# A change to a kernel

A Trainium2 kernel in raw Bass. Each change is traced through the code before it is run; then its result is given, and at the end why.

## The inputs

The reference program's inputs, by name, type and shape:

~~~text
x: float32 [64, 128, 128]
ctx_512: float32 [64, 120, 64]
L0_xattn_Wq: float32 [128, 128]
L0_xattn_Wkv: float32 [256, 64]
L0_xattn_Wo: float32 [128, 128]
L0_ffn_Wr: float32 [8, 128]
L0_ffn_br: float32 [8]
L0_ffn_W1: float32 [8, 512, 128]
L0_ffn_b1: float32 [8, 512]
L0_ffn_W2: float32 [8, 128, 512]
L0_ffn_b2: float32 [8, 128]
L1_xattn_ln1_g: float32 [128]
L1_xattn_ln1_b: float32 [128]
L1_xattn_ln2_g: float32 [128]
L1_xattn_ln2_b: float32 [128]
L1_xattn_a1_wq: float32 [16, 128, 32]
L1_xattn_a1_wk: float32 [16, 128, 32]
L1_xattn_a1_wv: float32 [16, 128, 32]
L1_xattn_a1_li1_w: float32 [512, 128]
L1_xattn_a1_li1_b: float32 [128]
L1_xattn_a1_lnx_g: float32 [128]
L1_xattn_a1_lnx_b: float32 [128]
L1_xattn_a1_lny_g: float32 [128]
L1_xattn_a1_lny_b: float32 [128]
L1_xattn_a1_ln3_g: float32 [128]
L1_xattn_a1_ln3_b: float32 [128]
L1_xattn_a1_li2_w: float32 [128, 512]
L1_xattn_a1_li2_b: float32 [512]
L1_xattn_a1_li3_w: float32 [512, 128]
L1_xattn_a1_li3_b: float32 [128]
L1_xattn_a2_wq: float32 [16, 128, 32]
L1_xattn_a2_wk: float32 [16, 64, 32]
L1_xattn_a2_wv: float32 [16, 64, 32]
L1_xattn_a2_li1_w: float32 [512, 128]
L1_xattn_a2_li1_b: float32 [128]
L1_xattn_a2_lnx_g: float32 [128]
L1_xattn_a2_lnx_b: float32 [128]
L1_xattn_a2_lny_g: float32 [64]
L1_xattn_a2_lny_b: float32 [64]
L1_xattn_a2_ln3_g: float32 [128]
L1_xattn_a2_ln3_b: float32 [128]
L1_xattn_a2_li2_w: float32 [128, 512]
L1_xattn_a2_li2_b: float32 [512]
L1_xattn_a2_li3_w: float32 [512, 128]
L1_xattn_a2_li3_b: float32 [128]
L1_ffn_router_w: float32 [128, 64]
L1_ffn_w1: float32 [64, 128, 128]
L1_ffn_w2: float32 [64, 64, 128]
~~~

## The kernel

This version passes the check below. Parts that the changes do not touch are left out, as marked.

~~~python
import concourse.bass as bass
from concourse import mybir
from contextlib import ExitStack
F32 = mybir.dt.float32
BF16 = mybir.dt.bfloat16
I32 = mybir.dt.int32
U32 = mybir.dt.uint32
ALU = mybir.AluOpType
ACT = mybir.ActivationFunctionType
AX = mybir.AxisListType
P = 128
TOK = 128
CTX = 120
LAT = 64
HEADS = 16
NG = 4
D0 = 8
D1 = 32
E0, FF0 = 8, 512
# ... lines 20 to 22 left out
def positive(n):
    return not isinstance(n, int) or n > 0
class Unit:
    def __init__(self, base, i, per, r):
        self.base, self.i, self.per, self.r = base, i, per, r
# ... lines 28 to 31 left out
def build_program(nc, t, out, NB=64):
    NTOK = NB * TOK
# ... lines 34 to 38 left out
    xn0_d = nc.dram_tensor("xn0_d", (NTOK + P, P), F32).ap()
    y0_d = nc.dram_tensor("y0_d", (NTOK, P), F32).ap()
    list0_d = nc.dram_tensor("list0_d", (SLOTS0, 1), I32).ap()
# ... lines 42 to 46 left out
    with ctx:
        def sb(name, shape, dt=F32):
            return ctx.enter_context(nc.sbuf_tensor(name, shape, dt))
        def sem(name):
            return ctx.enter_context(nc.semaphore(name))
        xres = sb("xres", [P, NB, P])
# ... lines 53 to 60 left out
        cst = sb("cst", [P, CST_WIDTH])
        cst_i = sb("cst_i", [P, CSTI_WIDTH], I32)
        ident = cst[:, 0:128]
        ones32 = cst[:, 128:160]
        iota64 = cst[:, 160:224]
        slot0 = cst[:, 224:232]
        kmask = cst[:, 232:236]
# ... lines 68 to 73 stand in the diff
        ltri = sb("ltri", [P, P], BF16)
        onesb = sb("onesb", [P, P], BF16)
        zeros = sb("zeros", [P, P])
        wqT0 = sb("wqT0", [P, P])
        wkvT0 = sb("wkvT0", [LAT, 2 * P])
        woT0 = sb("woT0", [P, P])
        wrT0 = sb("wrT0", [P, E0])
        br0 = sb("br0", [P, E0])
        rw1 = sb("rw1", [P, E1])
        wq, wk, wv, li1, li2, li3 = ([sb(f"{n}{a}", [P, 512]) for a in (1, 2)]
# ... lines 84 to 86 left out
                                  for n in ("li1b", "li3b", "g_ln", "b_ln"))
        cols = sb("cols", [P, 2, 6])
# ... lines 89 to 100 stand in the diff
        oT = sb("oT", [P, 2, 512])
        zS = sb("zS", [P, P])
        zT = sb("zT", [P, P])
        cS = sb("cS", [CTX, LAT])
        yT = sb("yT", [P, P])
        cT = yT[0:LAT, 0:CTX]
        denT = sb("denT", [P, 512])
# ... lines 108 to 112 left out
        hT = shared[:, 512:1024]
# ... lines 114 to 120 left out
        z3T = sb("z3T", [P, P])
        xnS = sb("xnS", [P, 2, P])
        xnT = sb("xnT", [P, P])
        st_h, st_x, st_c, st_3, st_n = (sb(n, [P, 10]) for n in
                                        ("st_h", "st_x", "st_c", "st_3", "st_n"))
# ... lines 126 to 138 left out
        count0 = sb("count0", [P, E0])
        count1 = sb("count1", [P, E1])
        pos = sb("pos", [P, E1])
# ... lines 142 to 144 left out
        dest = sb("dest", [P, 2, 4], U32)
# ... lines 146 to 164 left out
        etile, stile, btile = (rS[0:1, at:at + TILES0] for at in (0, P, 2 * P))
        etile_i = sb("etile_i", [1, TILES0], I32)
        base_i = sb("base_i", [1, TILES0], I32)
# ... lines 168 to 175 stand in the diff
        cb = [vS[:, 0, :], vS[:, 1, :], oT[:, 0, :], oT[:, 1, :]]
        poS = pT[:, 0, :].rearrange("p (b d) -> p b d", d=P)
        poT = pT[:, 1, :].rearrange("p (b d) -> p b d", d=P)
        csum2 = prob
        acc = pTm[:, 0, :].rearrange("p (b d) -> p b d", d=P)
        acc2 = pTm[:, 1, :].rearrange("p (b d) -> p b d", d=P)
        outS = kT[:, :].rearrange("p (b d) -> p b d", d=P)
# ... lines 183 to 189 stand in the diff
        s_load0 = sem("s_load0")
# ... lines 191 to 193 left out
        s_made = sem("s_made")
# ... lines 195 to 212 stand in the diff
        s_val, s_oTb = sem("s_val"), sem("s_oTb")
        s_hvar, s_hrstd = sem("s_hvar"), sem("s_hrstd")
        s_xvar, s_xrstd = sem("s_xvar"), sem("s_xrstd")
        s_cvar, s_crstd = sem("s_cvar"), sem("s_crstd")
        s_z, s_c = sem("s_z"), sem("s_c")
        s_ht = sem("s_ht")
        s_zT = sem("s_zT")
        s_qps, s_kps, s_vps = sem("s_qps"), sem("s_kps"), sem("s_vps")
# ... lines 221 to 223 left out
        s_li1 = sem("s_li1")
        s_xo = sem("s_xo")
        s_3var, s_3rstd = sem("s_3var"), sem("s_3rstd")
        s_z3, s_z3t, s_z3T = sem("s_z3"), sem("s_z3t"), sem("s_z3T")
        s_li2, s_gelu, s_li3 = sem("s_li2"), sem("s_gelu"), sem("s_li3")
        s_ss = sem("s_ss")
        s_sum = sem("s_sum")
        s_nvar, s_nrstd = sem("s_nvar"), sem("s_nrstd")
        s_xn, s_xnt, s_xnT = sem("s_xn"), sem("s_xnt"), sem("s_xnT")
        s_lgps = sem("s_lgps")
        s_lg = sem("s_lg")
# ... lines 235 to 237 left out
        s_cum = sem("s_cum")
        s_pos = sem("s_pos")
        s_cumr = sem("s_cumr")
        s_dest = sem("s_dest")
        s_xnd = [sem("s_xnd_even"), sem("s_xnd_odd")]
        s_sc = [sem("s_sc_even"), sem("s_sc_odd")]
# ... lines 244 to 265 left out
        NINIT = -(-(SLOTS0 // P) // P) + 2
        class Work:
# ... lines 268 to 274 left out
            def n(self, each, k=0):
                return self.i * (self.per * each) + ((self.base + self.off) * each + k)
            def l(self, each, k=0):
                return self.i * (self.per * each) + (self.off * each + k)
            def b(self, each, k=0):
                return self.i * (2 * each) + (self.first * each + k)
            def gb(self, each, k=0):
                return self.i * (2 * each) + ((self.base + self.first) * each + k)
            def pair(self, each):
                return self.i * each + self.first // 2 * each
        NPAIR = NB // 2
        def pipeline_a(eng, half, before_loop=None):
# ... lines 287 to 291 left out
                before_loop()
# ... lines 293 to 299 stand in the diff
                q, rr = divmod(r, 4)
                a = rr % 2
                return Work(i, 4, r - 2, 2 * q + rr // 2 - 2 * a, a, NB)
            def fixed(p):
                def at(d):
                    q = p + d
                    if 2 <= q < 2 * NB - 2:
                        return seq(0, q + 2)
                    ends = {-2: (0, 0, 0), 0: (1, 1, 0), 2 * NB - 1: (2 * NB - 2, NB - 2, 1),
                            2 * NB + 1: (2 * NB - 1, NB - 1, 1)}
                    return Work(0, 4, *ends[q], NB) if q in ends else None
# ... lines 311 to 336 left out
        def _(sp):
# ... lines 338 to 362 left out
            def start_lists():
                sp.wait_ge(s_const, 48)
                sp.wait_ge(s_made, 2)
                rows = SLOTS0 // P
# ... lines 367 to 372 left out
                sp.dma_start(xn0_d[NTOK:NTOK + P, :], zeros[:, :]).then_inc(s_init, 16)
# ... lines 374 to 381 left out
            def store_xn(v, dst):
                sp.wait_ge(s_xn, v.gb(1, 1))
# ... lines 384 to 409 stand in the diff
            sp.wait_ge(s_map, 1)
            def tile_ids(i, k, more):
                at = sp.value_load(base_i[0:1, bass.ds(i * RING + k, 1)], min_val=0,
# ... lines 413 to 416 left out
                sp.dma_start(ids[:, k:k + 1], list0_d[bass.ds(at, P), :]).then_inc(s_ids[k], 16)
# ... lines 418 to 469 left out
            for k in range(RC):
                sp.wait_ge(s_out[k], 16 * (NB // RC))
            sp.wait_ge(s_c0, 16 * n_c)
            for s in range(2):
                sp.wait_ge(s_xnd[s], 16 * NB)
# ... lines 475 to 543 stand in the diff
            def router_counts(v, b, n):
                pe.wait_ge(s_mask, v.gb(1, 1))
                mm(b[:, 0:n], ltri[:, :], mask_b[:, 0:n], start=True, stop=True)
                mm(b[:, n:2 * n], onesb[:, :], mask_b[:, 0:n], start=True, stop=True)\
                    .then_inc(s_cum, 1)
# ... lines 549 to 617 stand in the diff
            def tokens_in(u, q):
                k, i = u.r % RING, u.i + u.r // RING
                pe.wait_ge(s_g[k], u.base * 2 + i * 16 + 16)
                if positive(n := u.count(1, -1)):
                    pe.wait_ge(s_gT, n)
                tr(bank[q][:, 0:P], xg[:, k, :], ident).then_inc(s_gt, 1)
# ... lines 624 to 683 left out
            def denominators(t):
                pe.wait_ge(s_pexp, t.l(2, 2))
                for g in range(NG):
                    last = mm(dbank[32 * g:32 * g + 32, :], ones32[0:t.T, :], pTb[0:t.T, g, :],
                              start=True, stop=True)
                last.then_inc(s_den, 1)
# ... lines 690 to 701 left out
            def score_columns(u):
                s, T = u.slot, u.T
                pe.wait_ge(s_nmT, u.l(1, 1))
                for c in range(4):
                    for g in range(NG):
                        r = slice(32 * g, 32 * g + 32)
                        mm(core[0:T, g, c * P:(c + 1) * P], kT2[r, s, c * T:(c + 1) * T],
                           qT[r, s, c * P:(c + 1) * P], start=(c == 0), stop=False,
                           skip_group_check=True)
                    for g in range(NG):
                        r = slice(32 * g, 32 * g + 32)
                        last = mm(core[0:T, g, c * P:(c + 1) * P], pick[r, c, 0:T], nmT[r, :],
                                  start=False, stop=(c == 3), skip_group_check=True)
                last.then_inc(s_scoreT, 1)
            def half_b(at):
# ... lines 717 to 724 left out
                if t4 and t4.a:
                    pe.wait_ge(s_xn, t4.gb(1, 1))
                    tr(m0[:, 256:384], xnS[:, t4.bs, :], ident).then_inc(s_xnt, 1)
                if h:
                    if h.a:
                        pe.wait_ge(s_c, h.gb(1, 1))
                    pe.wait_ge(s_z, h.n(1, 1))
                    last = tr(m0[:, 0:P], zS[:, :], ident)
                    if h.a:
                        last = tr(m0[0:LAT, P:P + CTX], cS[:, :], ident[0:CTX, 0:CTX])
                    last.then_inc(s_ht, 1)
                if t:
# ... lines 737 to 742 stand in the diff
                    pe.wait_ge(s_zT, h.n(1, 1))
# ... lines 744 to 757 stand in the diff
                    project(h, dbank, wk[h.a][0:h.rk, :], y[:, :], h.T, s_kps)
                if t2:
                    pe.wait_ge(s_z3, t2.l(1, 1))
# ... lines 761 to 766 stand in the diff
                    project(h, obank, wq[h.a], zT[:, :], TOK, s_qps)
                if t2:
                    if t3:
                        pe.wait_ge(s_sum, t3.l(1, 1))
                    pe.wait_ge(s_z3T, t2.l(1, 1))
# ... lines 772 to 849 left out
                    step_c(i, k)
# ... lines 851 to 911 stand in the diff
                if positive(n := u.count(1, -1)):
                    act.wait_ge(s_yps, n)
                af(h0T[:, q, :], bank[4 + q][:, :], ACT.Relu).then_inc(s_hT, 1)
            ring_rounds(act, TILES0, lambda i, k, more: relu(Unit(0, i, RING, k), k % 2),
                        lambda last: None)
            def inputs_b(h):
                act.wait_ge(s_ht, h.n(1, 1))
                if positive(n := h.l(1, 0)):
                    act.wait_ge(s_vps, n)
                if h.a:
                    af(cT[:, :], m0[0:LAT, P:P + CTX], ACT.Identity,
                       bias=cols[0:LAT, 1, 3:4], scale=cols[0:LAT, 1, 2:3])
                else:
                    af(yT[:, :], m0[:, 0:P], ACT.Identity, bias=cols[:, 0, 3:4], scale=cols[:, 0, 2:3])
                af(zT[:, :], m0[:, 0:P], ACT.Identity, bias=cols[:, h.a, 1:2], scale=cols[:, h.a, 0:1])\
                    .then_inc(s_zT, 1)
            def half_b(at):
                u, t2, t4, t5, h = at(0), at(-2), at(-4), at(-5), at(1)
                if t4 and t4.a:
                    act.wait_ge(s_xnt, t4.gb(1, 1))
                if h:
                    inputs_b(h)
                if t4 and t4.a:
                    af(xnT[:, :], m0[:, 256:384], ACT.Copy).then_inc(s_xnT, 1)
# ... lines 936 to 941 stand in the diff
                        act.wait_ge(s_val, n)
# ... lines 943 to 955 stand in the diff
                    af(e4[:, :], v8[:, 0:TOPK], ACT.Exp, bias=nv0[:, :]).then_inc(s_el, 1)
                if h:
                    act.wait_ge(s_qps, h.n(1, 1))
                    af(qT[:, h.slot, :], obank[:, :], ACT.Copy).then_inc(s_q, 1)
                if t2:
                    act.wait_ge(s_li2, t2.l(1, 1))
                    for c in range(4):
                        last = af(hT[:, c * P:(c + 1) * P], m1[:, c * P:(c + 1) * P], ACT.Gelu,
                                  bias=b2c[t2.a][:, c:c + 1])
                    last.then_inc(s_gelu, 1)
# ... lines 966 to 1007 left out
        def _(pool):
            g_ = nc.gpsimd
            def rstd(st, rows=P, a=1.0, c=EPS):
                g_.tensor_scalar(st[0:rows, 8:9], st[0:rows, 7:8], a, c, ALU.mult, ALU.add)
                pool.drain()
                return g_.tensor_tensor(st[0:rows, 9:10], st[0:rows, 8:9], neghalf[0:rows, :], ALU.pow)
            def normalise(dst, src, st, rows=P):
                return g_.tensor_scalar(dst, src, st[0:rows, 6:7], st[0:rows, 9:10],
# ... lines 1016 to 1038 stand in the diff
                if positive(n := u.count(1, 1 - RING)):
                    pool.wait_ge(s_gt, n)
                    pool.nop(nofuse=True)
                g_.indirect_dma_start(out=xg[:, k, :], out_offset=None, in_=src,
                                      in_offset=bass.IndirectOffsetOnAxis(
# ... lines 1044 to 1059 left out
                def after(last):
                    for k in range(RING - LAG, RING):
                        scatter(Unit(base, last, RING, k), k, dst, idx)
# ... lines 1063 to 1163 left out
        def _(dve):
            v_ = nc.vector
            def after():
                dve.drain()
            def copy(o, i):
                return v_.tensor_copy(o, i)
            def norm_stats(st, src, done, rows=P):
                v_.bn_stats(st[0:rows, 0:6], src)
                after()
                v_.bn_aggr(st[0:rows, 6:8], st[0:rows, 0:6]).then_inc(done, 1)
# ... lines 1174 to 1224 stand in the diff
                copy(pay_i[:, s, :, 0], cst_i[:, 258 + 4 * s:262 + 4 * s])
            dve.wait_ge(s_load0, 16 * 6)
# ... lines 1227 to 1248 stand in the diff
                v_.max(out=v8[:, :], in_=lg[:, 0:E0])
                after()
                v_.max_index(i8[:, :], v8[:, :], lg[:, 0:E0])
                after()
                copy(i8f[:, 0:1], i8[:, 0:1])
                after()
                v_.tensor_scalar(mask_f[:, 0:E0], iota64[:, 0:E0], i8f[:, 0:1], None, ALU.is_equal)
                v_.tensor_scalar(mask_b[:, 0:E0], iota64[:, 0:E0], i8f[:, 0:1], None, ALU.is_equal)\
                    .then_inc(s_mask, 1)
# ... lines 1258 to 1266 stand in the diff
                v_.tensor_tensor(pos[:, 0:E0], posw[:, 0:E0], mask_f[:, 0:E0], ALU.mult)
                after()
                v_.tensor_reduce(dest_f[:, 0:1], pos[:, 0:E0], AX.X, ALU.add)
                after()
                if positive(n := v.pair(16)):
# ... lines 1272 to 1314 stand in the diff
            after()
# ... lines 1316 to 1331 left out
            v_.tensor_scalar(stile[:, :], etile[:, :], float(NTOK), None, ALU.mult)
# ... lines 1333 to 1340 stand in the diff
            dve.wait_ge(s_ffnw, 64)
# ... lines 1342 to 1344 left out
            def tokens_T(u, q):
# ... lines 1346 to 1348 left out
                copy(xgT[:, q, :], bank[q][:, 0:P]).then_inc(s_gT, 1)
# ... lines 1350 to 1566 left out
            def step_c(i, k):
# ... lines 1568 to 1570 left out
                v_.tensor_tensor(acc[:, k, :],
                                 xres[:, bass.ds(i * RC + k, 1), :].rearrange("p o d -> p (o d)"),
                                 bank[2 + q][:, 0:P], ALU.add).then_inc(s_acc, 1)
# ... lines 1574 to 1581 left out
                step_c(0, k)
# ... lines 1583 to 1589 stand in the diff
    c = np.zeros((P, CST_WIDTH), np.float32)
# ... lines 1591 to 1595 left out
    c[:, 232:236] = (p[:, None] // D0) % 4 == np.arange(4)
    c[:, 236] = -0.5
# ... lines 1598 to 1603 stand in the diff
    for s in range(2):
# ... lines 1605 to 1608 left out
def layouts(np, a):
    c = np.ascontiguousarray
    o = {"x": a["x"], "ctx": a["ctx_512"]}
    NB = a["x"].shape[0]
# ... lines 1613 to 1649 left out
    NB = a["x"].shape[0]
# ... lines 1651 to 1657 left out
~~~

## The check

Each version is built for the chip and then run in the instruction-level simulator with its race detector on. The run must end, and the outputs must be finite and agree with the reference within bounds. A version can fail by a data race, a semaphore race, a deadlock, NaN or inf, wrong values, a read of memory that it has not written, or a refusal by the build. The simulator fills memory that was never written with NaN and refuses most reads of bytes that still belong to an earlier tile.

## Change 1, to the kernel above

~~~diff
--- before.py
+++ after.py
@@ -68,6 +68,7 @@
         neghalf = cst[:, 236:237]
         tilenum = cst[0:1, 238:238 + TILES0]
         pick = cst[:, 318:830].rearrange("p (c t) -> p c t", c=4)
+        dimcol = cst[:, 830:958].rearrange("p (g m) -> p g m", g=NG)
         padlist0 = cst_i[:, 0:128]
         padlist1 = cst_i[:, 128:256]
         tokid = cst_i[:, 256:258]
@@ -89,12 +90,11 @@
         qT = sb("qT", [P, 2, 512])
         kT = sb("kT", [P, 512])
         kbd = sb("kbd", [P, NG, 512])
-        vS = sb("vS", [P, 2, 512])
-        nmax = sb("nmax", [P, 2, 4])
+        v_all = sb("vS", [P, 1024 + 32])
+        vS = v_all[:, 0:1024].rearrange("p (a w) -> p a w", a=2)
         prob = sb("prob", [P, 2, 512])
         pT = sb("pT", [P, 2, 512])
         pTm = sb("pTm", [P, 2, 512])
-        den = sb("den", [P, 2, HEADS])
         rd = sb("rd", [P, HEADS])
         rdx = sb("rdx", [P, 512])
         rS = sb("rS", [P, 512])
@@ -168,8 +168,8 @@
         kT2 = pTm
         pTb = kbd
         pTmb = (prob, pT)
-        nm = padlist0.bitcast(F32)
-        nmT = padlist1.bitcast(F32)
+        nm = rdx[:, 0:P]
+        nmT = rdx[:, P:2 * P]
         list1 = kbd[:, 0, 0:2 * (E1 + 4)].rearrange("p (e c) -> p e c", c=2)
         list1_i = list1.bitcast(I32)
         y127 = kbd[0:E1, 1, 0:P]
@@ -183,7 +183,6 @@
         core = ctx.enter_context(nc.psum_tensor("core", [P, 4, 512], F32))
         bank = [core[:, i, :] for i in range(4)]
         bank += [ctx.enter_context(nc.psum_tensor(f"bank{i}", [P, 512], F32)) for i in range(4, 8)]
-        sbank, tbank = bank[0:2], bank[2:4]
         obank, dbank = bank[4], bank[5]
         m0, m1 = bank[6], bank[7]
         s_const = sem("s_const")
@@ -195,18 +194,11 @@
         s_init = sem("s_init")
         s_c0 = sem("s_c0")
         s_q, s_k, s_v = sem("s_q"), sem("s_k"), sem("s_v")
-        s_kd = [sem(f"s_kd{g}") for g in range(NG)]
-        s_s = sem("s_s")
-        s_max = sem("s_max")
-        s_exp = sem("s_exp")
-        s_tr = sem("s_tr")
-        s_pt = [sem("s_pt_even"), sem("s_pt_odd")]
-        s_ptm = sem("s_ptm")
-        s_pv = sem("s_pv")
-        s_rd = sem("s_rd")
-        s_r = sem("s_r")
-        s_rs = sem("s_rs")
+        s_ascore, s_anm, s_anmt, s_anmT = sem("s_ascore"), sem("s_anm"), sem("s_anmt"), sem("s_anmT")
+        s_acols, s_aexp = sem("s_acols"), sem("s_aexp")
+        s_aden, s_adenT, s_aval = sem("s_aden"), sem("s_adenT"), sem("s_aval")
         s_oT = sem("s_oT")
+        s_res = sem("s_res")
         s_score, s_nm, s_nmt, s_nmT = sem("s_score"), sem("s_nm"), sem("s_nmt"), sem("s_nmT")
         s_scoreT, s_pexp, s_pmask = sem("s_scoreT"), sem("s_pexp"), sem("s_pmask")
         s_den, s_denT = sem("s_den"), sem("s_denT")
@@ -293,7 +285,7 @@
             with eng.Fori(3, NPAIR - 2) as i:
                 for r in range(2):
                     half(lambda d: Work(i, 2, r + d, r + d, 0, 0))
-            for p in range(NB - 4, NB + 4):
+            for p in range(NB - 4, NB + 5):
                 half(fixed(p))
         def pipeline_b(eng, half):
             def seq(i, r):
@@ -384,26 +376,13 @@
                 sp.nop(nofuse=True)
                 sp.dma_start(dst[bass.ds(v.batch * P, P), :], xnS[:, v.bs, :])\
                     .then_inc(s_xnd[v.bs], 16)
-            def spread_keys(h):
-                w = 4 * h.T
-                for g in range(NG):
-                    if g == 0:
-                        sp.wait_ge(s_k, h.n(1, 1))
-                        sp.nop(nofuse=True)
-                    if positive(n := h.n(4, g - 3)):
-                        sp.wait_ge(s_s, n)
-                        sp.nop(nofuse=True)
-                    rows = slice(32 * g, 32 * g + 32)
-                    sp.dma_start(kbd[rows, g, 0:w], kT[rows, 0:w]).then_inc(s_kd[g], 16)
             def half_a(at):
-                if at(1):
-                    spread_keys(at(1))
                 if at(0) and isinstance(at(0).i, int) and at(0).off < 4:
                     (start_lists, load_rest, load_layer1, load_experts0)[at(0).off]()
                 if at(0):
                     sp.dma_start(c_rows[at(0).batch], zeros4).then_inc(s_c0, 16)
-                if at(-2):
-                    store_xn(at(-2), xn0_d)
+                if at(-3):
+                    store_xn(at(-3), xn0_d)
             pipeline_a(sp, half_a)
             for s in range(2):
                 sp.wait_ge(s_sc[s], 16 * (NB // 2))
@@ -475,69 +454,6 @@
         @block.tensor
         def _(pe):
             mm, tr = nc.tensor.matmul, nc.tensor.transpose
-            def scores(u, g):
-                s, T = u.slot, u.T
-                if g == 0:
-                    pe.wait_ge(s_q, u.n(1, 1))
-                pe.wait_ge(s_kd[g], u.n(16, 16))
-                if positive(n := u.n(4, g - 1)):
-                    pe.wait_ge(s_exp, n)
-                o = sbank[g % 2]
-                if u.base == 0:
-                    last = mm(o[:, 0:4 * T], qT[:, s, 0:P], kbd[:, g, 0:4 * T],
-                              start=True, stop=True)
-                else:
-                    for c in range(4):
-                        last = mm(o[:, c * T:(c + 1) * T], qT[:, s, c * P:(c + 1) * P],
-                                  kbd[:, g, c * T:(c + 1) * T], start=True, stop=True)
-                last.then_inc(s_s, 1)
-            def scores_ahead(u, h, g):
-                if g < 2 and u:
-                    scores(u, g + 2)
-                if g >= 2 and h:
-                    scores(h, g - 2)
-            def transposes(u, g):
-                T = u.T
-                pe.wait_ge(s_exp, u.n(4, g + 1))
-                if positive(n := u.n(2, g // 2)):
-                    pe.wait_ge(s_pt[g % 2], n)
-                for c in range(4):
-                    last = tr(tbank[g % 2][0:T, c * P:(c + 1) * P],
-                              prob[:, g % 2, c * T:(c + 1) * T], ident)
-                last.then_inc(s_tr, 1)
-            def values(u, g):
-                s, T = u.slot, u.T
-                pe.wait_ge(s_pt[g % 2], u.n(2, g // 2 + 1))
-                if g == 0:
-                    pe.wait_ge(s_v, u.n(1, 1))
-                    if positive(n := u.n(1, 0)):
-                        pe.wait_ge(s_oT, n)
-                if u.base == 0:
-                    for j in range(4):
-                        last = mm(obank[32 * j:32 * j + 32, 0:P],
-                                  vS[0:T, s, (4 * g + j) * 32:(4 * g + j + 1) * 32],
-                                  pT[0:T, g % 2, j * P:(j + 1) * P], start=(g == 0), stop=(g == 3))
-                else:
-                    w = pT
-                    if u.a == 0:
-                        w = pTm
-                        pe.wait_ge(s_ptm, u.b(4, g + 1))
-                    for c in range(4):
-                        last = mm(obank[32 * c:32 * c + 32, g * P:(g + 1) * P],
-                                  vS[0:T, s, (4 * c + g) * 32:(4 * c + g + 1) * 32],
-                                  w[0:T, g % 2, c * P:(c + 1) * P], start=True, stop=True)
-                last.then_inc(s_pv, 1)
-            def spread(u):
-                pe.wait_ge(s_rd, u.n(1, 1))
-                if positive(n := u.n(1, 0)):
-                    pe.wait_ge(s_rs, n)
-                for g in range(1 if u.base == 0 else 4):
-                    w = slice(g * P, (g + 1) * P)
-                    last = tr(dbank[:, w], rdx[:, w], ident)
-                last.then_inc(s_r, 1)
-            def router_transpose(v, b):
-                pe.wait_ge(s_xn, v.gb(1, 1))
-                tr(b[:, 0:P], xnS[:, v.bs, :], ident).then_inc(s_xnt, 1)
             def router_logits(v, b, w, n):
                 pe.wait_ge(s_xnT, v.gb(1, 1))
                 mm(b[:, 0:n], xnT[:, :], w[:, :], start=True, stop=True).then_inc(s_lgps, 1)
@@ -549,69 +465,98 @@
             pe.wait_ge(s_const, 48)
             pe.wait_ge(s_load0, 16 * 6)
             pe.wait_ge(s_made, 4)
-            def inputs_T(h):
-                if h.base == 0:
+            def score_rows_a(u):
+                s, w = u.slot, 4 * CTX
+                pe.wait_ge(s_q, u.n(1, 1))
+                pe.wait_ge(s_k, u.n(1, 1))
+                for k in range(2):
+                    if positive(n := u.n(2, k - 1)):
+                        pe.wait_ge(s_aexp, n)
+                        pe.nop(nofuse=True)
+                    for g in (2 * k, 2 * k + 1):
+                        r = slice(32 * g, 32 * g + 32)
+                        last = mm(core[:, g, 0:w], qT[r, s, 0:P], kT2[r, s, 0:w], start=True, stop=True)
+                    last.then_inc(s_ascore, 1)
+            def score_columns_a(u):
+                s = u.slot
+                pe.wait_ge(s_anmT, u.n(1, 1))
+                for j in range(4):
+                    for g in range(NG):
+                        r = slice(32 * g, 32 * g + 32)
+                        mm(core[0:CTX, g, j * P:(j + 1) * P], kT2[r, s, j * CTX:(j + 1) * CTX],
+                           qT[r, s, 0:P], start=(j == 0), stop=False, skip_group_check=True)
+                    for g in range(NG):
+                        r = slice(32 * g, 32 * g + 32)
+                        last = mm(core[0:CTX, g, j * P:(j + 1) * P], pick[r, j, 0:CTX], nmT[r, :],
+                                  start=False, stop=(j == 3), skip_group_check=True)
+                last.then_inc(s_acols, 1)
+            def weights_a(t, g):
+                return pTmb[g // 2][0:CTX, g % 2, :] if t.slot else pTb[0:CTX, g, :]
+            def denominators_a(t):
+                pe.wait_ge(s_aexp, t.n(2, 2))
+                for g in range(NG):
+                    for j in range(4):
+                        last = mm(dbank[32 * j:32 * j + 32, 0:P], dimcol[0:CTX, g, :],
+                                  weights_a(t, g)[:, j * P:(j + 1) * P], start=(g == 0), stop=(g == 3))
+                last.then_inc(s_aden, 1)
+            def values_a(t):
+                pe.wait_ge(s_v, t.n(1, 1))
+                for g in range(NG):
+                    for j in range(4):
+                        last = mm(obank[32 * j:32 * j + 32, 0:P],
+                                  vS[0:CTX, t.slot, (4 * g + j) * 32:(4 * g + j + 1) * 32],
+                                  weights_a(t, g)[:, j * P:(j + 1) * P], start=(g == 0), stop=(g == 3))
+                last.then_inc(s_aval, 1)
+            def half_a(at):
+                u, t, t2, t3, t4, t5, h = (at(0), at(-1), at(-2), at(-3), at(-4), at(-5), at(1))
+                if u:
+                    score_rows_a(u)
+                if t3:
+                    pe.wait_ge(s_res, t3.n(1, 1))
+                if h:
+                    pe.wait_ge(s_z, h.n(1, 1))
                     pe.wait_ge(s_c, h.n(1, 1))
-                elif h.a:
-                    pe.wait_ge(s_c, h.gb(1, 1))
-                pe.wait_ge(s_z, h.n(1, 1))
-                last = tr(m0[:, 0:P], zS[:, :], ident)
-                if h.base == 0 or h.a:
-                    last = tr(m0[0:LAT, P:P + CTX], cS[:, :], ident[0:CTX, 0:CTX])
-                last.then_inc(s_ht, 1)
-            def half_a(at):
-                u, t, t2, t3, h, h2 = at(0), at(-1), at(-2), at(-3), at(1), at(2)
-                scores_ahead(u, h, 0)
+                    tr(m0[:, 0:P], zS[:, :], ident)
+                    tr(m0[0:LAT, P:P + CTX], cS[:, :], ident[0:CTX, 0:CTX]).then_inc(s_ht, 1)
+                if t3:
+                    pe.wait_ge(s_xn, t3.n(1, 1))
+                    tr(m0[:, 256:384], xnS[:, t3.bs, :], ident).then_inc(s_xnt, 1)
+                if t4:
+                    pe.wait_ge(s_lg, t4.n(1, 1))
+                if t5:
+                    pe.wait_ge(s_cumr, t5.n(1, 1))
+                if t:
+                    denominators_a(t)
                 if u:
-                    transposes(u, 0)
+                    pe.wait_ge(s_anm, u.n(1, 1))
+                    if t2:
+                        pe.wait_ge(s_oT, t2.n(1, 1))
+                    tr(obank[:, 0:P], nm, ident).then_inc(s_anmt, 1)
                 if h:
                     pe.wait_ge(s_zT, h.n(1, 1))
+                    if u:
+                        pe.wait_ge(s_v, u.n(1, 1))
                     mm(m1[:, 0:P], wqT0[:, :], zT[:, :], start=True, stop=True)
                     mm(m1[:, P:P + CTX], wkvT0[:, 0:P], cT[:, :], start=True, stop=True)
                     mm(m1[0:CTX, 256:384], cT[:, :], wkvT0[:, P:2 * P], start=True, stop=True)\
                         .then_inc(s_qps, 1)
-                if t:
+                if t2:
+                    pe.wait_ge(s_oT, t2.n(1, 1))
                     if t3:
-                        pe.wait_ge(s_lg, t3.n(1, 1))
-                    spread(t)
-                    values(t, 3)
-                scores_ahead(u, h, 1)
-                if u:
-                    transposes(u, 1)
-                if t2:
-                    if t:
-                        pe.wait_ge(s_rs, t.n(1, 1))
-                    router_transpose(t2, dbank)
-                if u:
-                    values(u, 0)
-                scores_ahead(u, h, 2)
-                if u:
-                    transposes(u, 2)
-                if t:
-                    pe.wait_ge(s_oT, t.n(1, 1))
-                    if h:
-                        pe.wait_ge(s_zT, h.n(1, 1))
-                    mm(m0[:, 0:P], oT[:, t.slot, 0:P], woT0[:, :], start=True, stop=True)\
+                        pe.wait_ge(s_xnT, t3.n(1, 1))
+                    mm(m0[:, 0:P], oT[:, t2.slot, 0:P], woT0[:, :], start=True, stop=True)\
                         .then_inc(s_li1, 1)
                 if u:
-                    values(u, 1)
+                    score_columns_a(u)
+                if t:
+                    values_a(t)
+                if t and (t3 or t4):
+                    pe.wait_ge(s_adenT, t.n(1, 1))
                 if t3:
-                    if h:
-                        pe.wait_ge(s_v, h.n(1, 1))
-                    router_counts(t3, m1, E0)
-                scores_ahead(u, h, 3)
-                if t2:
-                    router_logits(t2, dbank, wrT0, E0)
-                if u:
-                    transposes(u, 3)
-                if h2:
-                    if t:
-                        pe.wait_ge(s_nvar, t.n(1, 1))
-                    inputs_T(h2)
-                if u:
-                    values(u, 2)
-                if t3:
-                    pe.wait_ge(s_cumr, t3.n(1, 1))
+                    pe.wait_ge(s_xnT, t3.n(1, 1))
+                    router_logits(t3, dbank, wrT0, E0)
+                if t4:
+                    router_counts(t4, dbank[:, P:2 * P], E0)
             pipeline_a(pe, half_a)
             pe.wait_ge(s_map, 1)
             pe.wait_ge(s_ffnw, 64)
@@ -737,6 +682,12 @@
                     if u:
                         pe.wait_ge(s_q, u.n(1, 1))
                     values_b(t)
+                if t3:
+                    pe.wait_ge(s_gelu, t3.l(1, 1))
+                    for c in range(4):
+                        last = mm(m1[:, 0:P], hT[:, c * P:(c + 1) * P], li3[t3.a][:, c * P:(c + 1) * P],
+                                  start=(c == 0), stop=(c == 3))
+                    last.then_inc(s_li3, 1)
                 if t4 and t4.a:
                     pe.wait_ge(s_xnT, t4.gb(1, 1))
                 if h:
@@ -744,14 +695,6 @@
                 if u:
                     pe.wait_ge(s_nm, u.l(1, 1))
                     tr(m0[:, 0:P], nm[:, :], ident).then_inc(s_nmt, 1)
-                if t3:
-                    pe.wait_ge(s_gelu, t3.l(1, 1))
-                    for c in range(4):
-                        last = mm(m1[:, 0:P], hT[:, c * P:(c + 1) * P], li3[t3.a][:, c * P:(c + 1) * P],
-                                  start=(c == 0), stop=(c == 3))
-                    last.then_inc(s_li3, 1)
-                if u:
-                    score_columns(u)
                 if h:
                     if t:
                         pe.wait_ge(s_denT, t.l(1, 1))
@@ -761,6 +704,8 @@
                     if u:
                         pe.wait_ge(s_nmT, u.l(1, 1))
                     tr(m0[:, 384:512], z3[:, :], ident).then_inc(s_z3t, 1)
+                if u:
+                    score_columns(u)
                 if h:
                     if t:
                         pe.wait_ge(s_oTb, t.l(1, 1))
@@ -851,61 +796,45 @@
         @block.scalar
         def _(act):
             af = nc.scalar.activation
-            def exps(u, g):
-                act.wait_ge(s_max, u.n(4, g + 1))
-                if positive(n := u.n(4, g - 1)):
-                    act.wait_ge(s_tr, n)
-                T = u.T
-                for c in range(4):
-                    last = af(prob[:, g % 2, c * T:(c + 1) * T], sbank[g % 2][:, c * T:(c + 1) * T],
-                              ACT.Exp, bias=nmax[:, g % 2, c:c + 1],
-                              accum_out=den[:, u.slot, 4 * g + c:4 * g + c + 1])
-                last.then_inc(s_exp, 1)
-            def exps_ahead(u, h, g):
-                if g < 2 and u:
-                    exps(u, g + 2)
-                if g >= 2 and h:
-                    exps(h, g - 2)
-            def pt_even(u, g):
-                act.wait_ge(s_tr, u.n(4, g + 1))
-                if positive(n := u.n(4, g - 1)):
-                    act.wait_ge(s_pv, n)
-                af(pT[0:u.T, 0, :], tbank[0][0:u.T, :], ACT.Copy).then_inc(s_pt[0], 1)
-            def copy_spread(t, width):
-                act.wait_ge(s_r, t.n(1, 1))
-                if positive(n := t.n(1, 0)):
-                    act.wait_ge(s_oT, n)
-                af(rS[:, 0:width], dbank[:, 0:width], ACT.Copy).then_inc(s_rs, 1)
-            def inputs_T(h):
-                act.wait_ge(s_ht, h.n(1, 1))
-                if h.base == 0 or h.a:
-                    af(cT[:, :], m0[0:LAT, P:P + CTX], ACT.Copy)
-                af(zT[:, :], m0[:, 0:P], ACT.Copy).then_inc(s_zT, 1)
-            def copy_xnT(v, b):
-                act.wait_ge(s_xnt, v.gb(1, 1))
-                af(xnT[:, :], b[:, 0:P], ACT.Copy).then_inc(s_xnT, 1)
             act.wait_ge(s_x[0], 32)
             def half_a(at):
-                u, t, t2, h, h2 = at(0), at(-1), at(-2), at(1), at(2)
+                u, t, t3, h, h2 = at(0), at(-1), at(-3), at(1), at(2)
+                if t3:
+                    act.wait_ge(s_xnt, t3.n(1, 1))
+                if h:
+                    act.wait_ge(s_ht, h.n(1, 1))
+                    af(cT[:, :], m0[0:LAT, P:P + CTX], ACT.Copy)
+                    af(zT[:, :], m0[:, 0:P], ACT.Copy).then_inc(s_zT, 1)
+                if t3:
+                    af(xnT[:, :], m0[:, 256:384], ACT.Copy).then_inc(s_xnT, 1)
                 if u:
-                    pt_even(u, 0)
-                if t:
-                    copy_spread(t, P)
-                exps_ahead(u, h, 0)
+                    act.wait_ge(s_anmt, u.n(1, 1))
+                    af(nmT, obank[:, 0:P], ACT.Copy).then_inc(s_anmT, 1)
+                if h:
+                    act.wait_ge(s_qps, h.n(1, 1))
+                    af(qT[:, h.slot, 0:P], m1[:, 0:P], ACT.Copy).then_inc(s_q, 1)
+                    for j in range(4):
+                        last = af(kT2[:, h.slot, j * CTX:(j + 1) * CTX], m1[:, P:P + CTX], ACT.Identity,
+                                  bias=zeros[:, 0:1], scale=kmask[:, j:j + 1])
+                    last.then_inc(s_k, 1)
+                if u:
+                    act.wait_ge(s_acols, u.n(1, 1))
+                    for k in range(2):
+                        dst = pTmb[k][0:CTX, :, :] if u.slot else pTb[0:CTX, 2 * k:2 * k + 2, :]
+                        af(dst, core[0:CTX, 2 * k:2 * k + 2, :], ACT.Exp).then_inc(s_aexp, 1)
+                if h:
+                    if t:
+                        act.wait_ge(s_aval, t.n(1, 1))
+                    at_v = 512 * h.slot
+                    af(v_all[0:CTX, at_v:at_v + 544].rearrange("p (g w) -> p g w", g=NG)[:, :, 0:P]
+                       .rearrange("p g (j c) -> p g j c", j=4)[:, :, :, 0:D0],
+                       m1[0:CTX, 256:384].rearrange("p (g j d) -> p g j d", g=NG, j=4), ACT.Copy)\
+                        .then_inc(s_v, 1)
                 if h2:
                     if positive(n := h2.n(1, 0)):
                         act.wait_ge(s_ht, n)
                     act.nop(nofuse=True)
                     af(cS[:, :], ctx_sb[:, h2.batch, :], ACT.Copy).then_inc(s_c, 1)
-                exps_ahead(u, h, 1)
-                if t2:
-                    copy_xnT(t2, dbank)
-                if u:
-                    pt_even(u, 2)
-                exps_ahead(u, h, 2)
-                exps_ahead(u, h, 3)
-                if h2:
-                    inputs_T(h2)
             pipeline_a(act, half_a, before_loop=lambda: act.wait_ge(s_x[1], 32))
             def relu(u, q):
                 act.wait_ge(s_htr, u.count(1, 1))
@@ -936,6 +865,13 @@
                 if u:
                     act.wait_ge(s_nmt, u.l(1, 1))
                     af(nmT[:, :], m0[:, 0:P], ACT.Copy).then_inc(s_nmT, 1)
+                if h:
+                    act.wait_ge(s_kps, h.l(1, 1))
+                    af(kT2[:, h.slot, 0:4 * h.T], dbank[:, 0:4 * h.T], ACT.Copy).then_inc(s_k, 1)
+                if t2:
+                    act.wait_ge(s_z3t, t2.l(1, 1))
+                    af(z3T[:, :], m0[:, 384:512], ACT.Identity, bias=cols[:, t2.a, 5:6], scale=cols[:, t2.a, 4:5])\
+                        .then_inc(s_z3T, 1)
                 if u:
                     act.wait_ge(s_scoreT, u.l(1, 1))
                     if positive(n := u.l(1, 0)):
@@ -943,13 +879,6 @@
                     for k in range(2):
                         af(pTb[0:u.T, 2 * k:2 * k + 2, :], core[0:u.T, 2 * k:2 * k + 2, :], ACT.Exp,
                            scale=SCALE).then_inc(s_pexp, 1)
-                if h:
-                    act.wait_ge(s_kps, h.l(1, 1))
-                    af(kT2[:, h.slot, 0:4 * h.T], dbank[:, 0:4 * h.T], ACT.Copy).then_inc(s_k, 1)
-                if t2:
-                    act.wait_ge(s_z3t, t2.l(1, 1))
-                    af(z3T[:, :], m0[:, 384:512], ACT.Identity, bias=cols[:, t2.a, 5:6], scale=cols[:, t2.a, 4:5])\
-                        .then_inc(s_z3T, 1)
                 if t5 and t5.a:
                     act.wait_ge(s_v8, t5.b(1, 1))
                     af(expl[:, :], lg[:, :], ACT.Exp, bias=nv0[:, :], accum_out=esum[:, :])
@@ -1016,23 +945,36 @@
                                         ALU.subtract, ALU.mult)
             pool.wait_ge(s_const, 48)
             def half_a(at):
-                t, t3, h2 = at(-1), at(-3), at(2)
+                t2, t5, h2 = at(-2), at(-5), at(2)
                 if h2:
                     pool.wait_ge(s_hvar, h2.n(1, 1))
                     pool.nop(nofuse=True)
                     rstd(st_h).then_inc(s_hrstd, 1)
-                if t:
-                    pool.wait_ge(s_nvar, t.n(1, 1))
+                    pool.drain()
+                    if positive(n := h2.n(1, 0)):
+                        pool.wait_ge(s_ht, n)
+                        pool.nop(nofuse=True)
+                    normalise(zS[:, :], xres[:, h2.batch, :], st_h).then_inc(s_z, 1)
+                if t5:
+                    if t5.off == 0 and isinstance(t5.i, int):
+                        pool.wait_ge(s_init, 16 * NINIT)
+                    pool.wait_ge(s_dest, t5.n(1, 1))
+                    pool.nop(nofuse=True)
+                    g_.indirect_dma_start(out=list0_d, out_offset=bass.IndirectOffsetOnAxis(
+                        ap=dest[:, t5.bs, 0:1], axis=0), in_=tokid[:, t5.bs:t5.bs + 1],
+                        in_offset=None).then_inc(s_sc[t5.bs], 16)
+                if t2:
+                    pool.wait_ge(s_nvar, t2.n(1, 1))
                     pool.nop(nofuse=True)
                     rstd(st_n).then_inc(s_nrstd, 1)
-                if t3:
-                    if t3.off == 0 and isinstance(t3.i, int):
-                        pool.wait_ge(s_init, 16 * NINIT)
-                    pool.wait_ge(s_dest, t3.n(1, 1))
-                    pool.nop(nofuse=True)
-                    g_.indirect_dma_start(out=list0_d, out_offset=bass.IndirectOffsetOnAxis(
-                        ap=dest[:, t3.bs, 0:1], axis=0), in_=tokid[:, t3.bs:t3.bs + 1],
-                        in_offset=None).then_inc(s_sc[t3.bs], 16)
+                    pool.drain()
+                    if positive(n := t2.pair(16)):
+                        pool.wait_ge(s_xnd[t2.bs], n)
+                        pool.nop(nofuse=True)
+                    if positive(n := t2.n(1, -1)):
+                        pool.wait_ge(s_xnt, n)
+                        pool.nop(nofuse=True)
+                    normalise(xnS[:, t2.bs, :], xres[:, t2.batch, :], st_n).then_inc(s_xn, 1)
             pipeline_a(pool, half_a)
             def gather(u, k, src, ready):
                 ready(u, k)
@@ -1174,51 +1116,12 @@
             def normalise(dst, src, st, rows=P):
                 return v_.tensor_scalar(dst, src, st[0:rows, 6:7], st[0:rows, 9:10],
                                         ALU.subtract, ALU.mult)
-            def maxima(u, g):
-                T = u.T
-                dve.wait_ge(s_s, u.n(4, g + 1))
-                if positive(n := u.n(4, g - 1)):
-                    dve.wait_ge(s_exp, n)
-                v_.tensor_reduce(nmax[:, g % 2, :],
-                                 sbank[g % 2][:, 0:4 * T].rearrange("p (j t) -> p j t", j=4),
-                                 AX.X, ALU.max, negate=True).then_inc(s_max, 1)
-            def maxima_ahead(u, h, g):
-                if g < 2 and u:
-                    maxima(u, g + 2)
-                if g >= 2 and h:
-                    maxima(h, g - 2)
-            def pt_odd(u, g):
-                dve.wait_ge(s_tr, u.n(4, g + 1))
-                if positive(n := u.n(4, g - 1)):
-                    dve.wait_ge(s_pv, n)
-                copy(pT[0:u.T, 1, :], tbank[1][0:u.T, :]).then_inc(s_pt[1], 1)
-            def denominators(u):
-                dve.wait_ge(s_exp, u.n(4, 4))
-                v_.reciprocal(rd[:, :], den[:, u.slot, :])
-                after()
-                if positive(n := u.n(1, 0)):
-                    dve.wait_ge(s_r, n)
-                if u.base == 0:
-                    last = copy(rdx[:, 0:P].rearrange("p (j g x) -> p j g x", j=4, x=D0),
-                                rd[:, :].rearrange("p (g j) -> p j g", j=4).unsqueeze(3)
-                                .to_broadcast([P, 4, 4, D0]))
-                else:
-                    last = copy(rdx[:, :].rearrange("p (h x) -> p h x", x=D1),
-                                rd[:, :].unsqueeze(2).to_broadcast([P, HEADS, D1]))
-                last.then_inc(s_rd, 1)
-            def finish_core(u, width):
-                dve.wait_ge(s_rs, u.n(1, 1))
-                dve.wait_ge(s_pv, u.n(4, 4))
-                v_.tensor_tensor(oT[:, u.slot, 0:width], obank[:, 0:width], rS[:, 0:width],
-                                 ALU.mult).then_inc(s_oT, 1)
-            def bcast(col, n):
-                return col.unsqueeze(2).to_broadcast([P, 4, n])
             v_.memset(zeros[:, :], 0.0).then_inc(s_made, 1)
             v_.memset(onesb[:, :], 1.0)
             v_.memset(count0[:, :], 0.0)
             v_.memset(count1[:, :], 0.0)
-            v_.memset(vS[:, :, :], 0.0)
-            v_.memset(kbd[:, :, :], 0.0).then_inc(s_made, 1)
+            v_.memset(nm, 0.0)
+            v_.memset(v_all[:, :], 0.0).then_inc(s_made, 1)
             dve.wait_ge(s_const, 48)
             copy(ltri[:, :], xx[:, :]).then_inc(s_made, 1)
             for s in range(2):
@@ -1227,22 +1130,6 @@
             v_.tensor_scalar(wqT0[:, :], wqT0[:, :], float(D0) ** -0.5, None, ALU.mult)\
                 .then_inc(s_made, 1)
             dve.wait_ge(s_x[0], 32)
-            def project_a(h):
-                s = h.slot
-                dve.wait_ge(s_qps, h.n(1, 1))
-                copy(qT[:, s, 0:P], m1[:, 0:P]).then_inc(s_q, 1)
-                if positive(n := h.n(16, 0)):
-                    dve.wait_ge(s_kd[3], n)
-                v_.tensor_tensor(kT[:, 0:4 * CTX].rearrange("p (j t) -> p j t", j=4),
-                                 m1[:, P:P + CTX].unsqueeze(1).to_broadcast([P, 4, CTX]),
-                                 bcast(kmask, CTX), ALU.mult).then_inc(s_k, 1)
-                if positive(n := h.n(4, -4)):
-                    dve.wait_ge(s_pv, n)
-                for g in range(4):
-                    last = copy(vS[0:CTX, s, g * P:(g + 1) * P]
-                                .rearrange("p (j c) -> p j c", j=4)[:, :, 8 * g:8 * g + 8],
-                                m1[0:CTX, 256 + 32 * g:288 + 32 * g].rearrange("p (j d) -> p j d", j=4))
-                last.then_inc(s_v, 1)
             def choose_a(v):
                 dve.wait_ge(s_lg, v.n(1, 1))
                 dve.nop(nofuse=True)
@@ -1258,9 +1145,9 @@
             def dest_a(v):
                 s = v.bs
                 dve.wait_ge(s_cum, v.n(1, 1))
-                v_.tensor_tensor(pos[:, 0:E0], m1[:, 0:E0], count0[:, :], ALU.add)
-                after()
-                v_.tensor_tensor(count0[:, :], m1[:, E0:2 * E0], count0[:, :], ALU.add)\
+                v_.tensor_tensor(pos[:, 0:E0], dbank[:, P:P + E0], count0[:, :], ALU.add)
+                after()
+                v_.tensor_tensor(count0[:, :], dbank[:, P + E0:P + 2 * E0], count0[:, :], ALU.add)\
                     .then_inc(s_cumr, 1)
                 v_.tensor_tensor(posw[:, 0:E0], pos[:, 0:E0], slot0, ALU.add)
                 after()
@@ -1272,43 +1159,58 @@
                     dve.wait_ge(s_sc[s], n)
                 v_.tensor_scalar(tokid[:, s:s + 1], tokid[:, s:s + 1], 2.0 * P, None, ALU.add)
                 copy(dest[:, s, 0:1], dest_f[:, 0:1]).then_inc(s_dest, 1)
+            def maxima_a(u):
+                for k in range(2):
+                    dve.wait_ge(s_ascore, u.n(2, k + 1))
+                    dve.nop(nofuse=True)
+                    last = v_.tensor_reduce(nm.rearrange("p (g k) -> p g k", g=NG)[:, 2 * k:2 * k + 2, 0:4],
+                                            core[:, 2 * k:2 * k + 2, 0:4 * CTX]
+                                            .rearrange("p g (j t) -> p g j t", j=4),
+                                            AX.X, ALU.max, negate=True)
+                last.then_inc(s_anm, 1)
+            def reciprocals_a(t):
+                dve.wait_ge(s_aden, t.n(1, 1))
+                v_.transpose(out=denT[:, 0:P], in_=dbank[:, 0:P]).then_inc(s_adenT, 1)
+                after()
+                v_.reciprocal(rd[:, :].rearrange("p (b g) -> p b g", b=4),
+                              denT[:, 0:P].rearrange("p (b g x) -> p b g x", b=4, g=NG)[:, :, :, 0])
+                after()
+                v_.transpose(out=rS[:, 0:P].rearrange("p (h x) -> p h x", x=D0),
+                             in_=rd[:, :].unsqueeze(2).to_broadcast([P, HEADS, D0]))
             def half_a(at):
-                u, t, t2, t3, h, h2 = at(0), at(-1), at(-2), at(-3), at(1), at(2)
-                maxima_ahead(u, h, 0)
-                if h:
-                    project_a(h)
+                u, t, t2, t3, t4, h2 = at(0), at(-1), at(-2), at(-3), at(-4), at(2)
                 if h2:
+                    if positive(n := h2.n(1, 0)):
+                        dve.wait_ge(s_hrstd, n)
+                        dve.nop(nofuse=True)
                     norm_stats(st_h, xres[:, h2.batch, :], s_hvar)
+                if u:
+                    maxima_a(u)
                 if t:
-                    finish_core(t, P)
+                    reciprocals_a(t)
+                if t4:
+                    choose_a(t4)
                 if t2:
-                    dve.wait_ge(s_nrstd, t2.n(1, 1))
-                    if positive(n := t2.pair(16)):
-                        dve.wait_ge(s_xnd[t2.bs], n)
-                    normalise(xnS[:, t2.bs, :], xres[:, t2.batch, :], st_n).then_inc(s_xn, 1)
-                maxima_ahead(u, h, 1)
-                if u:
-                    pt_odd(u, 1)
+                    dve.wait_ge(s_li1, t2.n(1, 1))
+                    v_.tensor_tensor(xres[:, t2.batch, :], xres[:, t2.batch, :], m0[:, 0:P], ALU.add)\
+                        .then_inc(s_res, 1)
+                    after()
+                    if positive(n := t2.n(1, 0)):
+                        dve.wait_ge(s_nrstd, n)
+                        dve.nop(nofuse=True)
+                    norm_stats(st_n, xres[:, t2.batch, :], s_nvar)
+                if t:
+                    after()
+                    dve.wait_ge(s_aval, t.n(1, 1))
+                    v_.tensor_tensor(oT[:, t.slot, 0:P], obank[:, 0:P], rS[:, 0:P], ALU.mult)\
+                        .then_inc(s_oT, 1)
                 if t3:
-                    choose_a(t3)
-                if h2:
-                    dve.wait_ge(s_hrstd, h2.n(1, 1))
-                    normalise(zS[:, :], xres[:, h2.batch, :], st_h).then_inc(s_z, 1)
-                maxima_ahead(u, h, 2)
-                if t:
-                    dve.wait_ge(s_li1, t.n(1, 1))
-                    v_.tensor_tensor(xres[:, t.batch, :], xres[:, t.batch, :], m0[:, 0:P], ALU.add)
-                    after()
-                    norm_stats(st_n, xres[:, t.batch, :], s_nvar)
-                maxima_ahead(u, h, 3)
-                if t3:
-                    dest_a(t3)
-                if u:
-                    denominators(u)
-                    pt_odd(u, 3)
-                if t2:
-                    dve.wait_ge(s_lgps, t2.n(1, 1))
+                    dve.wait_ge(s_lgps, t3.n(1, 1))
+                    if t4:
+                        dve.wait_ge(s_cum, t4.n(1, 1))
                     v_.tensor_tensor(lg[:, 0:E0], dbank[:, 0:E0], br0[:, :], ALU.add).then_inc(s_lg, 1)
+                if t4:
+                    dest_a(t4)
             pipeline_a(dve, half_a, before_loop=lambda: dve.wait_ge(s_x[1], 32))
             after()
             v_.tensor_scalar(nt_i[:, :], count0[0:1, :], float(P - 1), None, ALU.add)
@@ -1333,8 +1235,6 @@
             after()
             v_.scalar_tensor_tensor(base_i[:, :], btile[:, :], float(P), stile[:, :], ALU.mult, ALU.add)
             copy(etile_i[:, :], etile[:, :]).then_inc(s_map, 1)
-            dve.wait_ge(s_init, 16 * NINIT)
-            v_.memset(nm[:, :], 0.0)
             dve.wait_ge(s_load, 16 * N_LOADS)
             for a in range(2):
                 v_.tensor_tensor(li3b[a][:, :], li3b[a][:, :], li1b[a][:, :], ALU.subtract)
@@ -1583,7 +1483,7 @@
             with dve.Fori(1, NB // RC) as i:
                 for k in range(RC):
                     step_c(i, k)
-CST_WIDTH = 238 + 80 + 512
+CST_WIDTH = 238 + 80 + 512 + 128
 CSTI_WIDTH = 256 + 2 + 8
 def constants(np, NB):
     ntok = NB * TOK
@@ -1598,6 +1498,8 @@
     c[:, 238:318] = np.arange(80)
     for k in range(4):
         c[p % 32 == k, 318 + 128 * k:318 + 128 * k + 128] = 1.0
+    for g in range(4):
+        c[:, 830 + 40 * g:838 + 40 * g] = 1.0
     n = np.zeros((P, CSTI_WIDTH), np.int32)
     n[:, 0:128] = ntok + np.arange(P)
     n[:, 128:256:2] = (TOPK * ntok + p)[:, None]
~~~

### Trace

1. Hunks in order.
- `dimcol` is a view of cst columns 830:958, and CST_WIDTH and `constants` grow to match.
- `v_all` is [P, 1056] with `vS` as a view. `nmax` and `den` go.
- `nm` and `nmT` move from the padlists to `rdx`. sbank/tbank and the old core semaphores go; s_ascore through s_aval and s_res arrive.
- The stage-a tail grows to NB+5.
- SP loses `spread_keys` and stores xn at -3.
- PE half_a is rewritten on core, obank, dbank, m0 and m1. In half_b, li3 and score_columns move.
- ACT half_a now makes q, k, v, the exps and nmT. Its half_b is reordered.
- Pool half_a now also runs both `normalise` calls.
- DVE half_a gets maxima_a and reciprocals_a and loses the normalises. The kbd memset and the later nm memset with its s_init wait go.

2. Constants. `c[:, 830 + 40 * g:838 + 40 * g]` gives offsets 0, 40, 80, 120. In blocks of 32 these are block g, columns 8g..8g+7. The last ends at 958 = 238+80+512+128. denominators_a therefore puts head (g,j) on dbank rows 32j+8g..+8, the rows values_a uses in obank.

3. Does the v layout match? The ACT view has w = 544/4 = 136, so an element lands at 136g+32j+d = (4g+j)*32+8g+d, which is where values_a reads. Slot 0's highest element is 408+96+7 = 511 and slot 1's is 1023; the view itself ends at 1056, the width of `v_all`. The other columns keep the memset zeros. Reuse of a slot is closed by `act.wait_ge(s_aval, t.n(1, 1))`, since t is h-2.

4. Core banks. In score_rows_a, row tile g writes only bank g. The wait u.n(2, k-1) for unit 5 is 9 then 10: unit 4's exp of banks 0-1, then of banks 2-3. In score_columns_a, start=(j==0) clears each bank once, and the columns of j=1..3 are then overwritten and added to by `pick`. The Trainium skill's page on PSUM states that rule for has_written bits. DVE has finished with core by then, because s_anmT follows s_anm.

5. nm and nmT. nm is zeroed before the first use, and columns 32g..32g+3 are rewritten. maxima_a(u) waits for s_ascore(u), which PE issues after its transpose of nm(u-1), and matmuls complete in order. ACT writes nmT(u) after s_anmt(u), which follows PE's columns of u-1. Both reuses are ordered.

6. Reciprocals. The 32x32 transposes give denT[32j+i, 32b+8g+x]. rd is indexed 4b+g, and the second transpose returns rS[32j+8g+x, 32b+i]. The mapping is right. The 3-D view with x=8 crosses head boundaries inside a block; read as a flat stream it works. `after()` stands between the dependent steps.

7. dbank. Logits wait for s_adenT. The lg read waits for s_lgps and, with t4, for s_cum. The next denominators wait for s_lg(t4) and s_cumr(t5). No PE write meets a DVE read here.

8. m0, m1, obank. ACT waits s_xnt and then s_ht before reading m0. li1 follows s_zT and s_xnT, and the next transposes follow s_res. m1 is guarded by s_v(u). obank: the nm transpose waits s_oT(t2), and values_a follows s_anmT. These close.

9. Deadlock, half p. PE's waits on s_q, s_k, s_z, s_c, s_xn, s_lg, s_cumr and s_oT(t2) are met by half p-1. s_anm, s_zT, s_anmT, s_adenT and s_mask come in an order that DVE and ACT can serve. Pool's wait on s_ht for h2.n(1,0) concerns unit h, whose z was made in p-1. No cycle is seen. The last half, p=NB+4, reaches t5 = NB-1.

10. zS and xnS as Pool outputs. zS waits for s_ht of the previous unit. xnS waits for s_xnd pair and for s_xnt at idx-1. The outputs are guarded.

11. Is the statistics buffer guarded as well? Pool runs `rstd(st_h).then_inc(s_hrstd, 1)`, then `pool.drain()`, possibly a wait on s_ht, then `normalise(zS[:, :], xres[...], st_h).then_inc(s_z, 1)`. That normalise reads st_h[:, 6:7] and st_h[:, 9:10], after the s_hrstd increment.
DVE, for the following unit, runs `dve.wait_ge(s_hrstd, n)` with n = h2.n(1, 0) and then `norm_stats`, whose `bn_aggr` writes st_h[:, 6:8].
First trips: at p=-2, DVE sets the statistics of unit 0, and Pool raises s_hrstd to 1. At p=-1, n = 1. DVE passes and writes the mean and variance of unit 1 while Pool's normalise of unit 0 may still be reading column 6. Nothing else stands between them: DVE has no u, t, t2, t3 or t4 yet.

12. Does a later half order it indirectly? At p=20, DVE starts norm_stats(22) after s_hrstd reaches 22. The read at risk is z of unit 21, made by Pool in half 19. DVE's waits on PE in half 19 (s_ascore, s_aden, s_li1, s_aval, s_lgps, s_cum) rest on a PE which in that half needed from Pool s_z of unit 20 and s_xn of unit 16, both made in Pool's half 18; DVE's direct waits on Pool there (s_hrstd, s_nrstd, s_sc) reach no further than Pool's half 18 either. So no path covers unit 21's normalise. The old code had normalise on DVE itself after s_hrstd, and the drain inside `norm_stats`, before the next `bn_aggr`, protected the buffer; that protection went with the move.

13. st_n has the same shape. DVE waits s_nrstd with t2.n(1,0), then bn_aggr writes st_n[:, 6:8]; Pool's normalise into xnS reads st_n[:, 6:7] after raising s_nrstd, and can be held first by s_xnd or s_xnt. DVE has by then waited s_lgps for t3, the unit before the one at risk, so that does not cover it either.

14. Remaining places. In half_b, score_columns now follows z3 and K work; li3 moves earlier and keeps its s_gelu wait. Whether rdx has another alias in stage b lies in left-out lines. kbd rows 120 to 127 lose their memset, and the visible reads of kbd stop at T.

15. Weighing. The arithmetic and the PSUM ordering hold, and no deadlock appears. The unordered pair bn_aggr write against Pool normalise read on st_h exists on every schedule, from unit 1 on, and the st_n pair joins later. The forecast is a report from the race detector on st_h; the wrong values it might cause would come behind it.

Verdict before the run: it fails with a data race (chance of passing: 10 in 100).

### Result

The version failed with a data race.

~~~text
RaceCondition: Single-core race (core 0)
WRITE(st_h) without proper synchronization with prior op READ(st_h) which is Pool instruction #8, but this WRITE is only synchronized with Pool instructions through #7.
Prior Instruction I-9017 :  PL TensorScalarPtr out=[dt.float32@zS_set:[[128, 128], [1, 128]]] in=[dt.float32@xres_set:[[8192, 128], [1, 128]], dt.float32@st_h_set+6:[[10, 128], [1, 1]], dt.float32@st_h_set+9:[[10, 128], [1, 1]]] op0=AluOpType.subtract reverse0=False op1=AluOpType.mult reverse1=False apply_transpose=False is_tensor_scalar_addr=False is_scalar_tensor_tensor=False is_tensor_tensor_scan=False negate_second_output=False  update:S[s_z]++1
Current Instruction I-11241 : DVE BNStatsAggregate out=[dt.float32@st_h_set+6:[[10, 128], [1, 2]]] in=[dt.float32@st_h_set:[[10, 128], [1, 6]]]  update:S[s_hvar]++1
~~~

## Trying a fix

Step 11 found this fault. The Pool TensorScalarPtr reading `st_h+6` and `st_h+9` and updating `s_z` is its `normalise`, and the DVE BNStatsAggregate updating `s_hvar` is `norm_stats`. The DVE wait must count `s_z`, raised by that last reader, instead of `s_hrstd`.

~~~diff
--- before.py
+++ after.py
@@ -1182,5 +1182,5 @@
                 if h2:
                     if positive(n := h2.n(1, 0)):
-                        dve.wait_ge(s_hrstd, n)
+                        dve.wait_ge(s_z, n)
                         dve.nop(nofuse=True)
                     norm_stats(st_h, xres[:, h2.batch, :], s_hvar)
~~~

With n = `h2.n(1, 0)`, `s_z` proves that the previous `normalise` has finished. Pool makes it after `s_ht` from PE's previous half, so no cycle appears. `st_n` is left: DVE's `s_li1` wait follows PE's `s_xn` wait for `t3`, which covers its last reader. The remaining risk is a second fault hidden by this early report, mainly in the reordered half_b or in aliases within left-out lines. Chance of passing: 77 in 100.

The patched version failed with a data race.

~~~text
PsumBankConflict: PSUM bank conflict (core 0): PE WRITE(bank5) and the earlier DVE READ(bank5) both use PSUM bank 5, partitions 0-31, and nothing orders them: the earlier instruction is DVE instruction #23 and engine PE is only synchronized with DVE instructions through #22. Two engines may not access one 2048-byte PSUM bank within the same 32-partition quadrant at the same time, reads included and whether or not their bytes overlap (here partitions 0-127 on DVE and 0-31 on PE): the bank is one single-ported RAM per partition and the hardware does not arbitrate. On trn2 the NEFF runs to completion and NRT reports TRAINIUM_NC_ERROR_TYPE_PSUM_COLLISION (NRT_EXEC_COMPLETED_WITH_ERR, code 1004), a colliding read can return corrupted data and a colliding Activation or DVE write is mostly dropped; measured for every pairing of a PE write, an Activation read or write and a DVE read or write in one block, clean across quadrants and across banks. Order the two with a semaphore wait, or put them on different banks. (neuron-cc's scheduler fences such pairs, in a pass concourse does not run; Til
~~~

### A second try, on top of the first

The `st_h` race is gone, and a second fault now shows. DVE instruction #23 reads bank 5, `dbank`, on partitions 0-127; PE writes partitions 0-31. The message is cut before any operand, so the pair is likely `reciprocals_a`'s transpose of unit 0 against the j=0 matmul of `denominators_a` for unit 1. In halves 1 and 2 neither `t3` nor `t4` exists, so `if t and (t3 or t4):`, added by the change, skips the `s_adenT` wait. Before denominators(1), PE waits for nothing that DVE raises after that transpose; `s_oT` for `t2` comes later. From half 3, `s_res` for `t3` or an earlier `s_adenT` wait covers it, so step 7 missed only the start. The repair must wait for `s_adenT` whenever `t` exists, before the next half can overwrite the bank.

~~~diff
--- before.py
+++ after.py
@@ -551,5 +551,5 @@
                 if t:
                     values_a(t)
-                if t and (t3 or t4):
+                if t:
                     pe.wait_ge(s_adenT, t.n(1, 1))
                 if t3:
~~~

Every `denominators_a` after the first now follows a wait for the previous unit's DVE transpose. DVE reaches that transpose after `s_hvar`, `maxima_a` and `s_aden`, all of which PE has already served, so the wait adds no cycle. The other PSUM reuses at the first and last halves recount as ordered. What remains is stage b, where half_b was reordered and much is left out; another fault could still hide there. Chance of passing: 80 in 100.

The patched version passed the check.

The run confirms both waits together in the simulator; the patched version was not run on a chip. The patch cures both faults and keeps both Pool normalises. It gives up the overlap of DVE's `norm_stats(st_h, ...)` with Pool's previous normalise, held in turn by `s_ht`. The added `s_adenT` wait is needed in half 1; in half 2 `s_res` would cover it. With the old conditional wait kept, a wait for the previous unit's count of `s_adenT` could instead stand before `denominators_a`; the same count there would wait for a transpose that itself waits for those matmuls. The message is cut before its operands, so the pair was inferred. On the printed lines, DVE's compute instructions, drains apart, count to #22 for the last `maxima_a` reduction of unit 1 and #23 for the transpose of unit 0, which agrees. The second try is wrong to list `s_hvar` among what PE serves: DVE raises it itself. The wait in front of it is on `s_z`, which Pool raises after an `s_ht` from PE's previous half, so there is still no cycle. The fear of a further stage-b fault did not come true in this check.

## Why change 1 failed

A write must be ordered after the earlier read, and a semaphore raised before that read proves nothing about it. The rule comes from the first message. Before the change both accesses stood on DVE, with normalise ahead of the next `bn_aggr` and the drain inside `norm_stats` between them.

The second fault has a rule of its own: two engines must be ordered on one PSUM bank within a quadrant, reads included and whichever bytes they use. The message and the Trainium skill's page on PSUM both state it. A wait that is conditional on units further back must be checked in the first halves, where those units do not exist.

A chip could be harmed (not run): the Trainium skill's architecture page calls unsynchronised concurrent access by independent engines a real hazard. A late Pool read would subtract the wrong mean. The collision on `dbank` could corrupt the DVE read.

The trace in hindsight. The forecast was right. Steps 11 and 12 decided it, and their counts hold: n = 1 at p=-1, and at p=20 unit 21's normalise is uncovered.

Step 7 is false where it says "No PE write meets a DVE read here." It looked at the waits of a full pipeline, and the second message found a pair that they do not cover. Step 15 repeats the error with "the PSUM ordering hold".

Step 13 is false where it says "st_n has the same shape" and so takes the `st_n` pair for unordered. It is right that `s_lgps` does not cover the read, but it did not follow `s_li1`. Before `norm_stats(st_n, ...)` of unit p-2, DVE waits `s_li1` for that unit. PE issues that matmul after `pe.wait_ge(s_xn, t3.n(1, 1))`, which is unit p-3's Pool normalise, the very read at risk. The pair is ordered.

Step 15 repeats this error too with "the st_n pair joins later". The patched version leaves the `st_n` guard as it was and passes.

Step 14 left the stage-b use of `rdx` to left-out lines. The patched version passes with whatever those lines hold; they are not printed, so the pass is the only evidence here.

To carry over. When a normalise moves to another engine behind its own rstd, check that the wait guarding the next overwrite of the statistics counts the last reader, not the rstd. Follow the writer's other waits through third engines before calling a sister buffer unprotected. Recount every conditional wait in the first and last halves, where the units it names are missing.
